# A change to a kernel

A Trainium2 kernel in raw Bass. Each change is traced through the code before it is run; then its result is given, and at the end why.

## The inputs

From the reference program:

~~~python
kernel_name = 'mk_xattn_ffn_d2_seqx_r8_d4d31c'
~~~

The reference program's inputs, by name, type and shape:

~~~text
x: float32 [16, 128, 128]
ctx_1024: float32 [16, 128, 128]
L0_xattn_Wq: float32 [128, 8]
L0_xattn_bq: float32 [8]
L0_xattn_Wout: float32 [128, 128]
L0_xattn_bout: float32 [128]
L0_ffn_fc1_A: float32 [32, 128, 64]
L0_ffn_fc1_B: float32 [32, 64, 512]
L0_ffn_fc2_A: float32 [32, 512, 64]
L0_ffn_fc2_B: float32 [32, 64, 128]
L0_ffn_fc1_logits: float32 [32]
L0_ffn_fc2_logits: float32 [32]
L1_xattn_Wq: float32 [128, 128]
L1_xattn_bq: float32 [128]
L1_xattn_Wk: float32 [128, 128]
L1_xattn_bk: float32 [128]
L1_xattn_Wv: float32 [128, 128]
L1_xattn_bv: float32 [128]
L1_xattn_Wo: float32 [128, 128]
L1_xattn_bo: float32 [128]
L1_ffn_w_r1: float32 [128, 32]
L1_ffn_b_r1: float32 [32]
L1_ffn_w_r2: float32 [32, 8]
L1_ffn_b_r2: float32 [8]
L1_ffn_w_h1: float32 [128, 32]
L1_ffn_b_h1: float32 [32]
L1_ffn_w_h2: float32 [32, 1]
L1_ffn_b_h2: float32 [1]
L1_ffn_expert_w1: float32 [8, 256, 64]
L1_ffn_expert_b1: float32 [8, 64]
L1_ffn_expert_w2: float32 [8, 64, 384]
L1_ffn_expert_b2: float32 [8, 384]
L1_ffn_w_s1: float32 [256, 64]
L1_ffn_b_s1: float32 [64]
L1_ffn_w_s2: float32 [64, 384]
L1_ffn_b_s2: float32 [384]
L1_ffn_shared_weight: float32 []
L1_ffn_w_f1: float32 [128, 256]
L1_ffn_b_f1: float32 [256]
L1_ffn_w_f2: float32 [256, 128]
L1_ffn_b_f2: float32 [128]
L1_ffn_integration_weight: float32 [128]
L1_ffn_mu: float32 [128]
~~~

## The kernel

This version passes the check below. Parts that the changes do not touch are left out, as marked.

~~~python
import numpy as np
import concourse.bass as bass
from concourse import mybir
from contextlib import ExitStack
B, S, D = 16, 128, 128
T = B * S
CH = 512
NCH = T // CH
BPC = CH // S
DH, HEADS = 8, 16
NF = S // 2 + 1
TOPK = int(2 * np.log(256))
PRIM, RANK, FF = 32, 64, 512
KC = PRIM * RANK // 128
FT = FF // 128
E, H, HT = 8, 64, 4
ITER = 2
EPS = 1e-5
NEG = -3.0e38
ORDER = (0, 7, 1, 2, 3, 4, 5, 6)
TILES = ((0, None), (1, 0), (1, 1), (2, 0), (2, 1), (3, 0), (3, 1))
NT = len(TILES)
PACK_A = [("wv", 128, D), ("wq8", 128, DH), ("bq8", 128, DH), ("log1", 128, PRIM), ("log2", 128, PRIM),
# ... lines 24 to 26 left out
VK = D + DH
VB = CH // VK
VG = -(-B // VB)
PACK_B = [("ew1", 128, 2 * E * H), ("ws1", 128, 4 * H), ("wq", 128, D),
# ... lines 31 to 36 left out
PACK_C = [("ew2", 128, HT * 3 * D), ("ws2", 128, 3 * D), ("eb2", 128, 3 * D)]
def columns(layout):
    at, out = 0, {}
    for name, rows, cols in layout:
        out[name] = (rows, at, cols)
        at += cols
    return out, at
def build(nc, d_xtok, d_xT, d_ctxT, d_packA, d_packB, d_packC, d_a1, d_b1, d_a2, d_b2, d_out):
    F, BF, U32 = mybir.dt.float32, mybir.dt.bfloat16, mybir.dt.uint32
    FR = mybir.dt.float32r
    ALU, ACT, AX = mybir.AluOpType, mybir.ActivationFunctionType, mybir.AxisListType
# ... lines 48 to 50 left out
    SCALE = 1.0 / float(np.sqrt(np.float32(D)))
    ctx = ExitStack()
    with ctx:
        def sb(name, shape, dt=F):
            return ctx.enter_context(nc.sbuf_tensor(name, shape, dt))
        sems = {}
        def sem(name):
            if name not in sems:
                sems[name] = ctx.enter_context(nc.semaphore(name))
            return sems[name]
        xtok_at = (nc.sbuf_base + 31) // 32 * 32
        xtok_f = sb("xtok", [128, B * D])
        xtok = xtok_f[:, :].rearrange("p (b d) -> p b d", b=B)
        xT = sb("xT", [128, T])
        ctxT_at = (nc.sbuf_base + 31) // 32 * 32
        ctxT = sb("ctxT", [128, T])
# ... lines 67 to 75 left out
        PIECE = KC * 128
        ring_at = nc.sbuf_base
        ring = sb("ring", [128, 5 * PIECE])
        def b1_piece(i):
            return ring[:, i * PIECE:(i + 1) * PIECE].rearrange("p (k n) -> p k n", n=FF)
        def a2_piece(f):
            at = (f + 4) % 5
            return ring[:, at * PIECE:(at + 1) * PIECE].rearrange("p (k n) -> p k n", k=KC)
        KP = PIECE // FF
        def A(name, a=0, b=None):
            r, at, n = colA[name]
            return pA[0:r, at + a:at + (n if b is None else b)]
        def W(name, a=0, b=None):
            r, at, n = colB[name]
            return pB[0:r, at + a:at + (n if b is None else b)]
        ps = ctx.enter_context(nc.psum_tensor("ps", [128, 8 * CH], F))
# ... lines 92 to 143 left out
        pT = att[:, 4].rearrange("p a (b k) -> p a b k", b=BPC)
        xi = sb("xi", [128, T])
        r1 = ctxT[0:33, 0:2 * CH].rearrange("p (a n) -> p a n", a=2)
        lg = sb("lg", [128, B, E])
# ... lines 148 to 176 left out
        def C(name):
            r, at, n = colC[name]
            return packC[0:r, at:at + n]
# ... lines 180 to 187 left out
        def placed(name, cols, at):
            return nc.alloc_sbuf_tensor_at(name, [128, cols], FR, offset=at)[:, :]
# ... lines 190 to 207 left out
        rr = ctxT[:, 3 * CH:4 * CH]
        res = xT
        def ck(c):
            return slice(c * CH, (c + 1) * CH)
        ident = A("ident")
        block = ctx.enter_context(nc.Block())
        def hid_bank(s, j):
            return bank[(1, 0, 5, 0, 5)[j] if s == 0 else (6, 7)[j % 2]]
        def vk_bank(g):
            return bank[2 + g % 2][:, 0:VB * VK].rearrange("p (b n) -> p b n", b=VB)
        STEPS = ITER * NCH
        ALPHA, BETA, GATE = 0, 1, 2
        def parts(s):
            return (BETA, GATE) if s < NCH else (BETA, ALPHA, GATE)
        def group(s, i):
            return 2 * s + i if s < NCH else 2 * NCH + 3 * (s - NCH) + i
        def group_of(s, part):
            return group(s, parts(s).index(part))
        def owner(n):
            s = next(r for r in range(STEPS) if n < group(r, len(parts(r))))
            return s, parts(s)[n - group(s, 0)]
        LAST = group(STEPS - 1, 2)
        def group_ps(n):
            return ps[:, (n % 2) * 3 * CH:(n % 2 + 1) * 3 * CH].rearrange("p (k n) -> p k n", k=3)
        HC = CH // 2
        def cut(i):
            return slice(i * HC, (i + 1) * HC)
        def refined(engine, n):
            engine.wait_ge(sem("xi") if n <= NCH else sem("res"), n if n <= NCH else n - NCH)
        def masked(s):
            return hm_odd if s % 2 else hm_even
        SLOTS = NCH + 2
        LN = {("ffn", 0): 0, ("ffn", 1): 1}
        for t in range(SLOTS):
            for which, c in (("att", t - 1), ("ffn", t + 2), ("rt", t - 2)):
                if 0 <= c < NCH:
                    LN[which, c] = len(LN)
        @block.sync
        def _(sp):
            for dst, src, name in ((pA[:, :], d_packA, "in_A"),
                                   (ctxT[:, 0:T // 2], d_ctxT[:, 0:T // 2], "in_ctx_0"),
                                   (ctxT[:, T // 2:T], d_ctxT[:, T // 2:T], "in_ctx_1"),
                                   (xtok[:, :, :], d_xtok, "in_xtok"), (xT[:, :], d_xT, "in_x"),
                                   (a1[:, :, :], d_a1, "in_a1")):
                sp.dma_start(dst, src).then_inc(sem(name), 16)
            for i in range(4):
                sp.dma_start(b1_piece(i), d_b1[:, i * KP:(i + 1) * KP, :]).then_inc(sem(f"in_b1_{i}"), 16)
            sp.dma_start(b2[:, :, :], d_b2).then_inc(sem("in_b2"), 16)
            for f in range(FT):
                if f:
                    sp.wait_ge(sem("w1_piece"), f)
                sp.dma_start(a2_piece(f), d_a2[:, :, f * 128:(f + 1) * 128]).then_inc(sem(f"in_a2_{f}"), 16)
            sp.dma_start(pB[:, :], d_packB).then_inc(sem("in_B"), 16)
            sp.dma_start(packC, d_packC).then_inc(sem("in_C"), 16)
            for c in range(NCH - 1):
                sp.wait_ge(sem("res"), c + 1)
                sp.dma_start(d_out[:, ck(c)], res[:, ck(c)]).then_inc(sem("out"), 16)
            for i in range(2):
                part = slice((NCH - 1) * CH + i * HC, (NCH - 1) * CH + (i + 1) * HC)
                sp.wait_ge(sem("res"), NCH + i)
                sp.dma_start(d_out[:, part], res[:, part]).then_inc(sem("out"), 16)
            sp.wait_ge(sem("out"), 16 * (NCH + 1))
        @block.gpsimd
        def _(pool):
            pool.memset(mhalf[:, :], -0.5).then_inc(sem("mhalf"), 1)
            pool.memset(ones[:, :], 1.0).then_inc(sem("ones"), 1)
            pool.wait_ge(sem("mhalf"), 1)
            pool.wait_ge(sem("veps"), 1)
            pool.tensor_tensor(rstd[:, :], veps[:, :], mhalf[:, :], ALU.pow).then_inc(sem("rstd"), 1)
            pool.wait_ge(sem("rstd"), 1)
            pool.wait_ge(sem("v_ps"), VG)
            pool.wait_ge(sem("k_ps"), NCH)
            pool.memset(r1[32:33, :, :], 1.0).then_inc(sem("r1one"), 1)
            pool.wait_ge(sem("r1one"), 1)
            for n in range(3 * NCH):
                pool.wait_ge(sem("lve"), n + 1)
                pool.tensor_tensor(lrs[:, n % 2, :], lve[:, n % 2, :], mhalf[:, 0:BPC], ALU.pow)\
                    .then_inc(sem("lrs"), 1)
        @block.scalar
        def _(act):
            act.wait_ge(sem("lgn"), 2)
            for i, n in enumerate(("log1", "log2")):
                act.activation(lg_e[:, i, :], A(n), ACT.Exp, bias=lg_n[:, i:i + 1],
                               accum_out=lg_n[:, 2 + i:3 + i]).then_inc(sem("lge"), 1)
            act.wait_ge(sem("cw_ps"), 1)
            act.activation(cw[:, :, :], bank[1][0:NF, 0:2 * D].rearrange("p (a d) -> p a d", a=2),
                           ACT.Copy).then_inc(sem("cw"), 1)
            act.wait_ge(sem("wvo_ps"), 1)
            act.activation(A("wv"), bank[6][:, 0:D], ACT.Copy).then_inc(sem("wvo"), 1)
            for g in range(VG):
                b0, nb = g * VB, min(VB, B - g * VB)
                act.wait_ge(sem("v_ps"), g + 1)
                act.wait_ge(sem("k8"), g + 1)
                act.activation(vtok[:, b0:b0 + nb, :], vk_bank(g)[:, 0:nb, 0:D], ACT.Copy)\
                    .then_inc(sem("v"), 1)
            for c in range(NCH):
                act.wait_ge(sem("k_ps"), c + 1)
                act.activation(kT[:, ck(c)], bank[6 + c % 2][:, :], ACT.Identity, bias=A("bk"))\
                    .then_inc(sem("k"), 1)
            act.wait_ge(sem("negmax"), 1)
            act.activation(ecor[:, 0, :], cor[:, 0, :], ACT.Exp, bias=red[:, 6:7]).then_inc(sem("ecor"), 1)
            act.wait_ge(sem("w1_ps"), 1)
            act.activation(w1[:, :], bank[6][:, :], ACT.Copy).then_inc(sem("w1"), 1)
            act.wait_ge(sem("y_ps"), 1)
            act.activation(yb[:, :], bank[4][:, 0:128], ACT.Identity, bias=A("bout")).then_inc(sem("yb"), 1)
            def ln_evac(which, c, dst):
                act.wait_ge(sem("zt_ps"), LN[which, c] + 1)
                act.activation(dst, bank[6][:, :], ACT.Copy).then_inc(sem("z"), 1)
            def z_ffn(c):
                if c >= 2:
                    act.wait_ge(sem("fh_ps"), FT * (c - 1))
                ln_evac("ffn", c, zT[:, c % 2, :])
            def z_att(c):
                if c >= 1:
                    act.wait_ge(sem("q_ps"), c)
                ln_evac("att", c, z3[:, :])
            def gelus(c, tiles):
                for f in tiles:
                    act.wait_ge(sem("fh_ps"), FT * c + f + 1)
                    if c >= 2:
                        act.wait_ge(sem("fo_ps"), c - 1)
                    act.activation(hB[:, c % 2, f, :], bank[2 + f % 2][:, :], ACT.Gelu_apprx_tanh)\
                        .then_inc(sem("fh"), 1)
            def q_evac(c):
                act.wait_ge(sem("q_ps"), c + 1)
                if c == 0:
                    act.wait_ge(sem("bqs"), 1)
                if c >= 2:
                    act.wait_ge(sem("s_ps"), c - 1)
                act.activation(qT[:, c % 2, :], bank[5][:, :], ACT.Identity, bias=bqs[:, 0:1], scale=SCALE)\
                    .then_inc(sem("q"), 1)
            def exps(c):
                act.wait_ge(sem("nmax"), c + 1)
                if c >= 2:
                    act.wait_ge(sem("pn"), c - 1)
                for j in range(BPC):
                    act.activation(prob[:, c % 2, j, :], bank[7][:, j * S:(j + 1) * S], ACT.Exp,
                                   bias=nmax[:, c % 2, j:j + 1], accum_out=psum_[:, c % 2, j:j + 1])\
                        .then_inc(sem("prob"), 1)
            def r1_gelu(c):
                act.wait_ge(sem("r1_ps"), c + 1)
                if c >= 2:
                    act.wait_ge(sem("lg_ps"), c - 1)
                act.activation(r1[0:32, c % 2, :], bank[4][0:32, :], ACT.Gelu, bias=W("br1"))\
                    .then_inc(sem("r1"), 1)
            def second_exp(c, n=1):
                act.wait_ge(sem("dl"), c + n)
                t = slice(c * BPC, (c + n) * BPC)
                act.activation(rt[:, 6, t], rt[:, 4, t], ACT.Exp).then_inc(sem("de"), 1)
            def expand_evac(c, ba, bb):
                for k in range(2):
                    act.wait_ge(sem("idx_ps"), 2 * c + k + 1)
                    act.activation(idx[:, c, k, :], bank[(ba, bb)[k]][:, :], ACT.Copy)\
                        .then_inc(sem("idx"), 1)
            def weights_evac(c, ba, bb):
                for k in range(2):
                    act.wait_ge(sem("c_ps"), 2 * c + k + 1)
                    act.activation(cb[:, c, k, :], bank[(ba, bb)[k]][:, :], ACT.Copy).then_inc(sem("cb"), 1)
# ... lines 366 to 399 left out
            for t in range(SLOTS):
# ... lines 401 to 434 left out
                if q:
                    ln_evac("rt", t - 2, xi[:, ck(t - 2)])
                if q:
                    r1_gelu(t - 2)
# ... lines 439 to 442 left out
            def state_high(s):
                c = s % NCH
                act.wait_ge(sem("hid_ps"), 5 * s)
                if s >= NCH:
                    act.wait_ge(sem("xi"), c + 1)
                act.activation(x_hi, xi[:, ck(c)], ACT.Copy).then_inc(sem("xhi"), 1)
                if s >= NCH:
                    act.wait_ge(sem("v1"), c + 1)
                    act.activation(v_hi, vT[:, ck(c)], ACT.Copy).then_inc(sem("vhi"), 1)
            def refine1(s):
                for j in range(2):
                    act.wait_ge(sem("f1_ps"), 2 * s + j + 1)
                    if s >= 1:
                        act.wait_ge(sem("f2_ps"), s)
                    act.activation(fh[:, j, :], bank[7 - j], ACT.Gelu, bias=W("bf1", j, j + 1))\
                        .then_inc(sem("fhg"), 1)
            def halt1(s):
                act.wait_ge(sem("h1_ps"), s + 1)
                if s >= 1:
                    act.wait_ge(sem("h2_ps"), s)
                    refined(act, s)
                act.activation(h1, bank[7], ACT.Gelu, bias=W("bh1")).then_inc(sem("h1f"), 1)
                act.activation(h1s, bank[7], ACT.Gelu, bias=W("bh1")).then_inc(sem("h1"), 1)
            def refine2(s):
                act.wait_ge(sem("f2_ps"), s + 1)
                if s >= 1:
                    refined(act, s)
                act.activation(rr, bank[7], ACT.Identity, bias=bfi[:, 0:1], scale=iwh[:, 0:1])\
                    .then_inc(sem("rr"), 1)
                act.wait_ge(sem("h2_ps"), s + 1)
                act.activation(th, bank[6], ACT.Tanh, bias=bh2h[:, 0:1], scale=0.5)\
                    .then_inc(sem("th"), 1)
            def squashed(s, part):
                n = group_of(s, part)
                if s >= 1:
                    act.wait_ge(sem("xn"), s)
                if part == BETA:
                    if s >= NCH:
                        act.wait_ge(sem("xi"), s % NCH + 1)
                    else:
                        act.wait_ge(sem("z"), LN["rt", s] + 1)
                    act.activation(ne, xi[:, ck(s % NCH)], ACT.Identity, bias=W("mu"), scale=-1.0)\
                        .then_inc(sem("ne"), 1)
                act.wait_ge(sem("part_ps"), n + 1)
                out = (al, bg[:, 0], bg[:, 1])[part]
                f, scale, bias = (ACT.Softplus, 1.0, W("bs2", BETA, BETA + 1)) if part == BETA else \
                    (ACT.Tanh, 0.5, bs2h[:, part:part + 1])
                act.activation(out[:, 0], group_ps(n)[:, 0], f, scale=scale, bias=bias).then_inc(sem("squash"), 1)
                act.activation(out[:, 1:3], group_ps(n)[:, 1:3], f, scale=scale).then_inc(sem("squash"), 1)
            def last_gate():
                n = group_of(STEPS - 1, GATE)
                for k in range(2):
                    act.wait_ge(sem("stream_ps"), k + 1)
                    act.activation(bg[:, 1, k], group_ps(n)[:, k, :], ACT.Tanh, scale=0.5,
                                   bias=0.0 if k else bs2h[:, GATE:GATE + 1]).then_inc(sem("stream"), 1)
                act.wait_ge(sem("stream_ps"), 3)
                for i in range(2):
                    act.activation(bg[:, 1, 2, cut(i)], group_ps(n)[:, 2, cut(i)], ACT.Tanh, scale=0.5)\
                        .then_inc(sem("stream"), 1)
            def last_hidden(i):
                act.wait_ge(sem("lf_ps"), 3 * i + 1)
                if i == 0:
                    act.wait_ge(sem("h2_ps"), STEPS - 1)
                act.activation(h1[0:32, cut(i)], bank[3 * i][0:32, 0:HC], ACT.Gelu, bias=W("bh1")[0:32])\
                    .then_inc(sem("lfh"), 1)
                for j in range(2):
                    act.wait_ge(sem("lf_ps"), 3 * i + j + 2)
                    act.activation(fh[:, j, cut(i)], bank[3 * i + j + 1][:, 0:HC], ACT.Gelu,
                                   bias=W("bf1", j, j + 1)).then_inc(sem("lfh"), 1)
            def last_halt(i):
                act.wait_ge(sem("lh2_ps"), i + 1)
                if i == 0:
                    act.wait_ge(sem("res"), NCH - 1)
                act.activation(th[:, cut(i)], bank[1 + i][:, 0:HC], ACT.Tanh, bias=bh2h[:, 0:1], scale=0.5)\
                    .then_inc(sem("lth"), 1)
            act.wait_ge(sem("consts"), 4)
            for s in range(STEPS):
                if s + 1 < STEPS:
                    hidden_gelus(s + 1)
                if s == 0:
                    second_exp(NCH - 2, 2)
                if s == 1:
                    weights_evac(NCH - 1, 7, 6)
                if s >= 2:
                    refine2(s - 2)
                squashed(s, BETA)
                if s + 2 < STEPS:
                    state_high(s + 2)
                if s >= 1:
                    refine1(s - 1)
                if s == 0:
                    expand_evac(NCH - 1, 7, 6)
                    weights_evac(NCH - 2, 7, 6)
                if s >= 1:
                    halt1(s - 1)
                squashed(s, parts(s)[1])
                if NCH <= s < STEPS - 1:
                    squashed(s, GATE)
            last_gate()
            refine2(STEPS - 2)
            for i in range(2):
                last_hidden(i)
            for i in range(2):
                last_halt(i)
        @block.vector
        def _(dve):
            chain = [0]
            def link(ins):
                chain[0] += 1
                ins.then_inc(sem("dve_chain"), 1)
                dve.wait_ge(sem("dve_chain"), chain[0])
            dve.wait_ge(sem("in_A"), 16)
            for i, n in enumerate(("log1", "log2")):
                dve.tensor_reduce(lg_n[:, i:i + 1], A(n), AX.X, ALU.max, negate=True)\
                    .then_inc(sem("lgn"), 1)
            dve.wait_ge(sem("bvo_ps"), 1)
            dve.tensor_tensor(bvo[:, :], bank[7][:, 0:1], A("bo"), ALU.add).then_inc(sem("bvo"), 1)
            for g in range(VG):
                b0, nb = g * VB, min(VB, B - g * VB)
                dve.wait_ge(sem("v_ps"), g + 1)
                dve.tensor_tensor(qk[:, 1, b0 * DH:(b0 + nb) * DH].rearrange("p (b c) -> p b c", c=DH),
                                  vk_bank(g)[:, 0:nb, D:VK],
                                  A("bq8").unsqueeze(1).to_broadcast([128, nb, DH]), ALU.add)\
                    .then_inc(sem("k8"), 1)
            dve.wait_ge(sem("in_xtok"), 16)
            for b in range(B):
                dve.bn_stats(st[:, b, :], xtok[:, b, :]).then_inc(sem("st"), 1)
            for b in range(B):
                dve.wait_ge(sem("st"), b + 1)
                dve.bn_aggr(mv[:, b, :], st[:, b, :]).then_inc(sem("mv"), 1)
            dve.wait_ge(sem("mv"), B)
            dve.tensor_scalar(veps[:, :], mv[:, :, 1], EPS, None, ALU.add).then_inc(sem("veps"), 1)
            dve.wait_ge(sem("lge"), 2)
            link(dve.reciprocal(lg_n[:, 4:6], lg_n[:, 2:4]))
            for i in range(2):
                for half in range(2):
                    p = slice(64 * half, 64 * half + 64)
                    dve.tensor_scalar(wcol[p, i, :], lg_e[p, i, half:PRIM:2], lg_n[p, 4 + i:5 + i], None,
                                      ALU.mult).then_inc(sem("wcol"), 1)
            dve.wait_ge(sem("wcol"), 4)
            dve.wait_ge(sem("in_a1"), 16)
            dve.tensor_tensor(a1[:, :, :], a1[:, :, :], wcol[:, 0, :].unsqueeze(2).to_broadcast([128, KC, D]),
                              ALU.mult).then_inc(sem("a1s"), 1)
            dve.wait_ge(sem("q8_ps"), 1)
            qps = bank[0][:, 0:128].rearrange("p (b c) -> p b c", c=DH)
            colsum = bank[0][:, 256:264].unsqueeze(1).to_broadcast([128, B, DH])
            mean = mv[:, :, 0:1].to_broadcast([128, B, DH])
            bq_b = A("bq8").unsqueeze(1).to_broadcast([128, B, DH])
            link(dve.tensor_tensor(qt[:, 0], colsum, mean, ALU.mult))
            link(dve.tensor_tensor(qt[:, 1], qps, qt[:, 0], ALU.subtract))
            dve.wait_ge(sem("rstd"), 1)
            link(dve.tensor_tensor(qt[:, 2], qt[:, 1], rstd[:, :].unsqueeze(2).to_broadcast([128, B, DH]),
                                   ALU.mult))
# ... lines 596 to 650 left out
            for c in range(NCH):
                xv = xT[:, ck(c)].rearrange("p (b h c) -> p b h c", b=BPC, h=HEADS)
                yv = yb[:, c * BPC * DH:(c + 1) * BPC * DH].rearrange("p (b c) -> p b c", b=BPC)\
                    .unsqueeze(2).to_broadcast([128, BPC, HEADS, DH])
# ... lines 655 to 667 left out
            def ln_scale(which, c):
                n = LN[which, c]
                t = bank[n % 2]
                dve.wait_ge(sem("lrs"), n + 1)
                if n >= 2:
                    dve.wait_ge(sem("zt_ps"), n - 1)
                for j in range(BPC):
                    dve.tensor_scalar(ztok[:, n % 2, j, :], t[:, j * D:(j + 1) * D], lmv[:, n % 2, j, 0:1],
                                      lrs[:, n % 2, j:j + 1], ALU.subtract, ALU.mult)\
                        .then_inc(sem("ztok"), 1)
            def ffn_add(c):
                dve.wait_ge(sem("fo_ps"), c + 1)
                dve.tensor_tensor(xT[:, ck(c)], bank[4][:, :], xT[:, ck(c)], ALU.add)\
                    .then_inc(sem("x2"), 1)
            def att_max(c):
                dve.wait_ge(sem("s_ps"), c + 1)
                dve.tensor_reduce(nmax[:, c % 2, :], bank[7][:, :].rearrange("p (b k) -> p b k", b=BPC),
                                  AX.X, ALU.max, negate=True).then_inc(sem("nmax"), 1)
            def att_norm(c):
                dve.wait_ge(sem("prob"), BPC * (c + 1))
                link(dve.reciprocal(prec[:, c % 2, :], psum_[:, c % 2, :]))
                if c >= 2:
                    dve.wait_ge(sem("pt_ps"), c - 1)
                dve.tensor_tensor(pn[:, c % 2], prob[:, c % 2],
                                  prec[:, c % 2, :].unsqueeze(2).to_broadcast([128, BPC, S]), ALU.mult)\
                    .then_inc(sem("pn"), 1)
            def att_pt(c):
                dve.wait_ge(sem("pt_ps"), c + 1)
                if c >= 2:
                    dve.wait_ge(sem("o_ps"), c - 1)
                dve.tensor_copy(pT[:, c % 2], bank[5][:, :].rearrange("p (b k) -> p b k", b=BPC))\
                    .then_inc(sem("pT"), 1)
            def att_add(c):
                dve.wait_ge(sem("o_ps"), c + 1)
                dve.scalar_tensor_tensor(xT[:, ck(c)], bank[7][:, :], bvo[:, 0:1], xT[:, ck(c)],
                                         ALU.add, ALU.add).then_inc(sem("x3"), 1)
            def route(c):
                t = slice(c * BPC, (c + 1) * BPC)
                iota = W("iota").unsqueeze(1).to_broadcast([128, BPC, E])
                def spread(i):
                    return rt[:, i, t].unsqueeze(2).to_broadcast([128, BPC, E])
# ... lines 709 to 725 left out
                link(dve.tensor_tensor(rt[:, 5, t], rt[:, 1, t], rt[:, 3, t], ALU.is_lt))
            def weigh(c, n=1):
                t = slice(c * BPC, (c + n) * BPC)
                pq, sq = pq_2[:, :, 0:n * BPC], sq_2[:, :, 0:n * BPC]
                dve.wait_ge(sem("de"), c + 1)
                link(dve.tensor_scalar(pq[:, 1, :], rt[:, 6, t], 1.0, None, ALU.add))
                link(dve.reciprocal(pq[:, 0, :], pq[:, 1, :]))
                link(dve.tensor_tensor(pq[:, 1, :], rt[:, 6, t], pq[:, 0, :], ALU.mult))
                link(dve.tensor_scalar(pq[:, :, :], pq[:, :, :], swc[:, 3:4], None, ALU.mult))
                link(dve.tensor_tensor(sq[:, :, :], pq[:, :, :],
                                       rt[:, 5, t].unsqueeze(1).to_broadcast([128, 2, n * BPC]), ALU.mult))
                link(dve.tensor_tensor(pq[:, :, :], pq[:, :, :], sq[:, :, :], ALU.subtract))
                for k in range(2):
                    dve.tensor_tensor(cf2[:, k, t], sq[:, k, :], pq[:, 1 - k, :], ALU.add)\
                        .then_inc(sem("cf2"), 1)
            def slot_masks(c):
                dve.wait_ge(sem("idx"), 2 * c + 2)
                for k in range(2):
                    p = slice(64 * k, 64 * k + 64)
                    dve.tensor_scalar(m72[p, ck(c)], idx[p, c, k, :], W("bias_expert")[p], None, ALU.is_equal)\
                        .then_inc(sem("m72"), 1)
            def kept(s, j):
                c = s % NCH
                dve.wait_ge(sem("hid"), HT * s + j + 1)
                if j == 1:
                    dve.wait_ge(sem("idx"), 2 * (c + 1))
                if s >= 1 or j == 3:
                    dve.wait_ge(sem("hlo"), HT * s + (0, -1, 2)[j - 1])
                dve.scalar_tensor_tensor(hm[j % 2], idx[:, c, :, :], W("tile_expert", j, j + 1),
                                         hid[:, j, :].unsqueeze(1).to_broadcast([128, 2, CH]),
                                         ALU.is_equal, ALU.mult).then_inc(sem("hm"), 1)
            def lower(s, j):
                out = masked(s)
                if j == 0:
                    dve.wait_ge(sem("hid"), HT * s + 1)
                    dve.wait_ge(sem("hhi_0"), s + 1)
                    if s >= 2:
                        dve.wait_ge(sem("part_ps"), group(s - 1, 0))
                if j:
                    i = slice(2 * j - 1, 2 * j + 1)
                    dve.wait_ge(sem("hm"), (HT - 1) * s + j)
                    dve.tensor_copy(out[:, 0, i, :], hm[j % 2]).then_inc(sem("hhi"), 1)
                    dve.wait_ge(sem("hhi"), (HT - 1) * s + j)
                    dve.tensor_tensor(out[:, 1, i, :], hm[j % 2], out[:, 0, i, :].bitcast(F), ALU.subtract)\
                        .then_inc(sem("hlo"), 1)
                else:
                    dve.tensor_tensor(out[:, 1, 0, :], hid[:, 0, :], out[:, 0, 0, :].bitcast(F), ALU.subtract)\
                        .then_inc(sem("hlo"), 1)
            def state_split(s):
                c = s % NCH
                if s >= 1:
                    dve.wait_ge(sem("hid_ps"), 5 * s)
                if s < 2:
                    dve.tensor_copy(x_hi, xi[:, ck(c)]).then_inc(sem("xhi"), 1)
                dve.wait_ge(sem("xhi"), s + 1)
                dve.tensor_tensor(x_lo, xi[:, ck(c)], x_hi.bitcast(F), ALU.subtract).then_inc(sem("xlo"), 1)
                if s >= NCH:
                    dve.wait_ge(sem("vhi"), c + 1)
                    dve.tensor_tensor(v_lo, vT[:, ck(c)], v_hi.bitcast(F), ALU.subtract).then_inc(sem("vlo"), 1)
            def hidden_masked(s, next_state):
                kept(s, 1)
                if s == 1:
                    weigh(NCH - 2, 2)
                kept(s, 2)
                lower(s, 0)
                lower(s, 1)
                kept(s, 3)
                lower(s, 2)
                if next_state:
                    state_split(s + 1)
                shared_halves(s)
                lower(s, 3)
            def shared_halves(s):
                dve.wait_ge(sem("hs"), s + 1)
                dve.wait_ge(sem("hsu"), s + 1)
                dve.tensor_tensor(hsh[64:128, s % 2, :], hs[64:128, :], hsh[64:128, s % 2, :].bitcast(F),
                                  ALU.subtract).then_inc(sem("hsl"), 1)
            ln_stats("ffn", 0)
            ln_scale("ffn", 0)
            def consts():
                dve.wait_ge(sem("in_B"), 16)
                dve.tensor_scalar(bqs[:, :], W("bq"), SCALE, None, ALU.mult).then_inc(sem("bqs"), 1)
                dve.tensor_scalar(iwh[:, :], W("iw"), 0.5, None, ALU.mult).then_inc(sem("consts"), 1)
                dve.tensor_scalar(bfi[:, :], W("bf2"), W("iw"), 0.5, ALU.mult, ALU.mult).then_inc(sem("consts"), 1)
                dve.tensor_scalar(bh2h[:, :], W("bh2"), 0.5, None, ALU.mult).then_inc(sem("consts"), 1)
                dve.tensor_copy(others[:, :], W("others")).then_inc(sem("others"), 1)
                dve.tensor_scalar(bs2h[:, :], W("bs2"), 0.5, None, ALU.mult).then_inc(sem("consts"), 1)
            def shared_share():
                dve.wait_ge(sem("swe"), 1)
                link(dve.tensor_scalar(swc[:, 1:2], swc[:, 0:1], 1.0, None, ALU.add))
                link(dve.reciprocal(swc[:, 2:3], swc[:, 1:2]))
                link(dve.tensor_scalar(swc[:, 3:4], swc[:, 2:3], -1.0, 1.0, ALU.mult, ALU.add))
            def bias_parts():
                dve.wait_ge(sem("in_C"), 16)
                bias, sel = C("eb2"), "sel_e"
                link(dve.tensor_copy(piece[:, 0, 0:3 * D], bias))
                link(dve.tensor_tensor(brem[:, 0:3 * D], bias, piece[:, 0, 0:3 * D], ALU.subtract))
                link(dve.tensor_copy(piece[:, 1, 0:3 * D], brem[:, 0:3 * D]))
                link(dve.tensor_tensor(brem[:, 3 * D:6 * D], brem[:, 0:3 * D], piece[:, 1, 0:3 * D],
                                       ALU.subtract))
                link(dve.tensor_copy(piece[:, 2, 0:3 * D], brem[:, 3 * D:6 * D]))
                link(dve.tensor_scalar(bp_e[:, :], piece[:, 0, 0:3 * D], W(sel, 0, 1), None, ALU.mult))
                link(dve.scalar_tensor_tensor(bp_e[:, :], piece[:, 1, 0:3 * D], W(sel, 1, 2), bp_e[:, :],
                                              ALU.mult, ALU.add))
                dve.scalar_tensor_tensor(bp_e[:, :], piece[:, 2, 0:3 * D], W(sel, 2, 3), bp_e[:, :],
                                         ALU.mult, ALU.add).then_inc(sem("bp"), 1)
            def weights_low():
                dve.wait_ge(sem("ew2_hi"), 2)
                dve.tensor_tensor(ew2_lo[:, :], C("ew2"), ew2_hi[:, :].bitcast(F), ALU.subtract)\
                    .then_inc(sem("ew2_lo"), 1)
                dve.tensor_tensor(ws2_lo[:, :], C("ws2"), ws2_hi[:, :].bitcast(F), ALU.subtract)\
                    .then_inc(sem("ew2_lo"), 1)
            consts()
            ln_stats("ffn", 1)
            ln_scale("ffn", 1)
            bias_parts()
            weights_low()
            for t in range(SLOTS):
                f, a, q, x = (0 <= t - i < NCH for i in range(4))
                if t + 2 < NCH:
                    ln_stats("ffn", t + 2)
                if q:
                    att_add(t - 2)
                if t + 2 < NCH:
                    ln_scale("ffn", t + 2)
                if x and not f:
                    slot_masks(t - 3)
                if q:
                    ln_stats("rt", t - 2)
                if t == SLOTS - 1:
                    kept(0, 1)
                    lower(0, 0)
                if a:
                    att_max(t - 1)
# ... lines 860 to 881 left out
                if t == 3:
                    dve.wait_ge(sem("z"), LN["rt", 0] + 1)
                    state_split(0)
                if f:
                    ln_stats("att", t)
# ... lines 887 to 892 left out
            kept(0, 3)
            state_split(1)
            lower(0, 2)
            shared_halves(0)
# ... lines 897 to 899 left out
            def last_factors():
                s, c = STEPS - 1, NCH - 1
                v = vT[:, ck(c)]
                def twice(a):
                    return a.unsqueeze(1).to_broadcast([128, 2, CH])
                dve.wait_ge(sem("part_ps"), group(s - 1, 2) + 1)
                link(dve.scalar_tensor_tensor(last_w[:, 0, 1:3], cb[:, c], 0.5, twice(v), ALU.mult, ALU.mult))
                link(dve.tensor_scalar(last_w[:, 0, 0], v, swc[:, 2:3], 0.5, ALU.mult, ALU.mult))
                dve.wait_ge(sem("ne"), s + 1)
                link(dve.tensor_tensor(last_w[:, 1, 1:3], cb[:, c], twice(ne), ALU.mult))
                link(dve.tensor_scalar(last_w[:, 1, 0], ne, swc[:, 2:3], None, ALU.mult))
            def stepped(s):
                c, it2 = s % NCH, s >= NCH
                x, v = xi[:, ck(c)], vT[:, ck(c)]
                def thrice(a):
                    return a.unsqueeze(1).to_broadcast([128, 3, CH])
                if s == STEPS - 1:
                    dve.wait_ge(sem("squash"), 2 * group_of(s, BETA) + 2)
                    link(dve.tensor_tensor(bg[:, 0], bg[:, 0], last_w[:, 1], ALU.mult))
                    dve.wait_ge(sem("squash"), 2 * group_of(s, ALPHA) + 2)
                    link(dve.scalar_tensor_tensor(al, al, 1.0, last_w[:, 0], ALU.add, ALU.mult))
                    link(dve.tensor_tensor(al, al, bg[:, 0], ALU.add))
                    return
                dve.wait_ge(sem("ne"), s + 1)
                dve.wait_ge(sem("squash"), 2 * group_of(s, BETA) + 2)
                if it2:
                    link(dve.tensor_tensor(bg[:, 0], bg[:, 0], thrice(ne), ALU.mult))
                    dve.wait_ge(sem("squash"), 2 * group_of(s, ALPHA) + 2)
                    link(dve.scalar_tensor_tensor(al, al, 1.0, thrice(v), ALU.add, ALU.mult))
                    link(dve.scalar_tensor_tensor(al, al, 0.5, bg[:, 0], ALU.mult, ALU.add))
                    link(dve.tensor_tensor(al[:, 1:3], al[:, 1:3], cb[:, c], ALU.mult))
                    dve.wait_ge(sem("squash"), 2 * group_of(s, GATE) + 2)
                    link(dve.scalar_tensor_tensor(bg[:, 1], bg[:, 1], 1.0, al, ALU.add, ALU.mult))
                    both = bg[:, 1]
                    link(dve.scalar_tensor_tensor(both[:, 0], both[:, 0], swc[:, 2:3], both[:, 1],
                                                  ALU.mult, ALU.add))
                    link(dve.tensor_tensor(both[:, 0], both[:, 0], both[:, 2], ALU.add))
                else:
                    dve.wait_ge(sem("squash"), 2 * group_of(s, GATE) + 2)
                    dve.wait_ge(sem("cb"), 2 * (c + 1))
                    link(dve.tensor_tensor(bg[:, 0, 1:3], bg[:, 0, 1:3], cb[:, c], ALU.mult))
                    link(dve.scalar_tensor_tensor(bg[:, 1], bg[:, 1], 1.0, bg[:, 0], ALU.add, ALU.mult))
                    link(dve.scalar_tensor_tensor(bg[:, :, 0], bg[:, :, 0], swc[:, 2:3], bg[:, :, 1],
                                                  ALU.mult, ALU.add))
                    link(dve.tensor_tensor(bg[:, :, 0], bg[:, :, 0], bg[:, :, 2], ALU.add))
                    dve.tensor_tensor(v, bg[:, 0, 0], ne, ALU.mult).then_inc(sem("v1"), 1)
                    link(dve.tensor_tensor(bg[:, 1, 0], bg[:, 1, 0], ne, ALU.mult))
                if s >= 1:
                    dve.wait_ge(sem("h1_ps"), s)
                dve.scalar_tensor_tensor(xn, bg[:, 1, 0], 0.05, x, ALU.mult, ALU.add).then_inc(sem("xn"), 1)
            def last_stepped():
                s = STEPS - 1
                x, g = xi[:, ck(s % NCH)], bg[:, 1]
                for k in range(2):
                    dve.wait_ge(sem("stream"), k + 1)
                    link(dve.scalar_tensor_tensor(g[:, k], g[:, k], 1.0, al[:, k], ALU.add, ALU.mult))
                    link(dve.scalar_tensor_tensor(g[:, 0], g[:, k], 0.05, g[:, 0] if k else x, ALU.mult, ALU.add))
                dve.wait_ge(sem("h1_ps"), s)
                for i in range(2):
                    dve.wait_ge(sem("stream"), 3 + i)
                    link(dve.scalar_tensor_tensor(g[:, 2, cut(i)], g[:, 2, cut(i)], 1.0, al[:, 2, cut(i)],
                                                  ALU.add, ALU.mult))
                    dve.scalar_tensor_tensor(xn[:, cut(i)], g[:, 2, cut(i)], 0.05, g[:, 0, cut(i)],
                                             ALU.mult, ALU.add).then_inc(sem("xn"), 1)
            def last_refine():
                c = (NCH - 1) * CH
                for i in range(2):
                    dve.wait_ge(sem("lth"), i + 1)
                    link(dve.tensor_scalar(th[:, cut(i)], th[:, cut(i)], 1.0, iwh[:, 0:1], ALU.add, ALU.mult))
                for i in range(2):
                    out = slice(c + i * HC, c + (i + 1) * HC)
                    dve.wait_ge(sem("lf2_ps"), i + 1)
                    link(dve.scalar_tensor_tensor(rr[:, cut(i)], bank[3 * i][:, 0:HC], W("bf2"), th[:, cut(i)],
                                                  ALU.add, ALU.mult))
                    dve.tensor_tensor(res[:, out], xT[:, out], rr[:, cut(i)], ALU.add).then_inc(sem("res"), 1)
            def refine(s):
                c = s % NCH
                dve.wait_ge(sem("rr"), s + 1)
                dve.wait_ge(sem("th"), s + 1)
                link(dve.scalar_tensor_tensor(rr, th, 1.0, rr, ALU.add, ALU.mult))
                if s < NCH:
                    dve.tensor_tensor(xi[:, ck(c)], xi[:, ck(c)], rr, ALU.add).then_inc(sem("xi"), 1)
                    dve.wait_ge(sem("xi"), s + 1)
                    link(dve.tensor_tensor(xT[:, ck(c)], xT[:, ck(c)], xi[:, ck(c)], ALU.add))
                else:
                    dve.tensor_tensor(res[:, ck(c)], xT[:, ck(c)], rr, ALU.add).then_inc(sem("res"), 1)
            def state_next_split(s):
                dve.wait_ge(sem("xn"), s + 1)
                if s >= 1:
                    refined(dve, s)
                dve.tensor_copy(xn_hi, xn).then_inc(sem("xnhi"), 1)
                dve.wait_ge(sem("xnhi"), s + 1)
                dve.tensor_tensor(xn_lo, xn, xn_hi.bitcast(F), ALU.subtract).then_inc(sem("xnlo"), 1)
            def halt_low(s):
                dve.wait_ge(sem("h1"), s + 1)
                dve.tensor_tensor(h1s[32:64, :], h1[32:64, :], h1s[32:64, :].bitcast(F), ALU.subtract)\
                    .then_inc(sem("h1lo"), 1)
            for s in range(STEPS):
                if s >= 1:
                    stepped(s - 1)
                if s >= 2:
                    refine(s - 2)
                if s >= 1:
                    state_next_split(s - 1)
                if s + 1 < STEPS:
                    hidden_masked(s + 1, s + 2 < STEPS)
                if s == STEPS - 1:
                    last_factors()
                if s >= 1:
                    halt_low(s - 1)
                if s == 0:
                    slot_masks(NCH - 1)
            stepped(STEPS - 1)
            last_stepped()
            refine(STEPS - 2)
            last_refine()
        @block.tensor
        def _(pe):
            def mm(out, lhsT, rhs, start=True, stop=True):
                return pe.matmul(out, lhsT, rhs, start=start, stop=stop)
            pe.wait_ge(sem("ones"), 1)
            pe.wait_ge(sem("in_A"), 16)
            mm(bank[1][0:NF, 0:D], A("cl"), A("wout"))
            mm(bank[1][0:NF, D:2 * D], A("sl"), A("wout")).then_inc(sem("cw_ps"), 1)
            mm(bank[0][:, 256:264], ones[:, :], A("wq8"))
            mm(bank[6][:, 0:D], A("wv"), A("wo")).then_inc(sem("wvo_ps"), 1)
            mm(bank[7][:, 0:1], A("wo"), A("bv")).then_inc(sem("bvo_ps"), 1)
            pe.wait_ge(sem("wvo"), 1)
            pe.wait_ge(sem("in_ctx_0"), 16)
            for g in range(VG):
                if g * VB + VB > B // 2:
                    pe.wait_ge(sem("in_ctx_1"), 16)
                if g >= 2:
                    pe.wait_ge(sem("v"), g - 1)
                    pe.wait_ge(sem("k8"), g - 1)
                for j in range(min(VB, B - g * VB)):
                    b = g * VB + j
                    last = mm(vk_bank(g)[:, j, :], ctxT[:, b * S:(b + 1) * S],
                              pA[:, colA["wv"][1]:colA["wv"][1] + VK])
                last.then_inc(sem("v_ps"), 1)
            for c in range(NCH):
                if c >= 2:
                    pe.wait_ge(sem("k"), c - 1)
                if c == 1:
                    pe.wait_ge(sem("bvo"), 1)
                mm(bank[6 + c % 2][:, :], A("wk"), ctxT[:, ck(c)]).then_inc(sem("k_ps"), 1)
            pe.wait_ge(sem("in_x"), 16)
            for b in range(B):
                last = mm(bank[0][:, b * DH:(b + 1) * DH], xT[:, b * S:(b + 1) * S], A("wq8"))
            last.then_inc(sem("q8_ps"), 1)
            def compose_w1(i):
                pe.wait_ge(sem(f"in_b1_{i}"), 16)
                for k in range(i * KP, (i + 1) * KP):
                    last = mm(bank[6][:, :], a1[:, k, :], b1_piece(i)[:, k % KP, :],
                              start=k == 0, stop=k == KC - 1)
                last.then_inc(sem("w1_ps" if i == KC // KP - 1 else "w1_piece"), 1)
# ... lines 1056 to 1072 left out
            def compose_w2(f):
                pe.wait_ge(sem(f"in_a2_{f}"), 16)
                for k in range(KC):
                    last = mm(bank[7][:, f * D:(f + 1) * D], a2_piece(f)[:, k, :], b2[:, k, :],
                              start=k == 0, stop=k == KC - 1)
                if f == FT - 1:
                    last.then_inc(sem("w2_ps"), 1)
            def ln_tok(which, c, ready):
                n = LN[which, c]
                pe.wait_ge(sem(ready), c + 1)
                if n >= 2:
                    pe.wait_ge(sem("ztok"), BPC * (n - 1))
                for j in range(BPC):
                    t = c * BPC + j
                    last = pe.transpose(bank[n % 2][:, j * 128:(j + 1) * 128], xT[:, t * 128:(t + 1) * 128],
                                        ident)
                last.then_inc(sem("tok_ps"), 1)
            FILL = {("att", 0): 5, ("att", 1): 4, ("att", 2): 9, ("rt", 2): 2, ("rt", 3): 14}
            def busy(n, out):
                for _ in range(n):
                    pe.wait_ge(sem("ew2_hi"), 1)
                    mm(out, ew2_hi[:, 0:D], ew2_hi[:, 0:CH])
            def ln_zt(which, c):
                n = LN[which, c]
                if n == 0:
                    pe.wait_ge(sem("w1"), 1)
                else:
                    pe.wait_ge(sem("z"), n)
                busy(FILL.get((which, c), 0), bank[6])
                pe.wait_ge(sem("ztok"), BPC * (n + 1))
                for j in range(BPC):
                    last = pe.transpose(bank[6][:, j * 128:(j + 1) * 128], ztok[:, n % 2, j, :], ident)
                last.then_inc(sem("zt_ps"), 1)
            def ffn_up(c, tiles):
                pe.wait_ge(sem("z"), LN["ffn", c] + 1)
                for f in tiles:
                    n = FT * c + f
                    if n >= 2:
                        pe.wait_ge(sem("fh"), n - 1)
                    mm(bank[2 + f % 2][:, :], w1[:, f * 128:(f + 1) * 128], zT[:, c % 2, :])\
                        .then_inc(sem("fh_ps"), 1)
            def ffn_down(c, tiles):
                if c >= 1:
                    pe.wait_ge(sem("x2"), c)
                if c >= 3:
                    pe.wait_ge(sem("lg"), c - 2)
                for f in tiles:
                    pe.wait_ge(sem("fh"), FT * c + f + 1)
                    last = mm(bank[4][:, :], w2[:, f, :], hB[:, c % 2, f, :],
                              start=f == 0, stop=f == FT - 1)
                if f == FT - 1:
                    last.then_inc(sem("fo_ps"), 1)
            def q_proj(c):
                pe.wait_ge(sem("z"), LN["att", c] + 1)
                if c >= 1:
                    pe.wait_ge(sem("pT"), c)
                mm(bank[5][:, :], W("wq"), z3[:, :]).then_inc(sem("q_ps"), 1)
            def scores(c):
                pe.wait_ge(sem("q"), c + 1)
                if c >= 1:
                    pe.wait_ge(sem("x3"), c)
                for j in range(BPC):
                    b = c * BPC + j
                    last = mm(bank[7][:, j * S:(j + 1) * S], qT[:, c % 2, j * S:(j + 1) * S],
                              kT[:, b * S:(b + 1) * S])
                last.then_inc(sem("s_ps"), 1)
            def probs_t(c):
                pe.wait_ge(sem("pn"), c + 1)
                for j in range(BPC):
                    last = pe.transpose(bank[5][:, j * S:(j + 1) * S], pn[:, c % 2, j, :], ident)
                last.then_inc(sem("pt_ps"), 1)
            def att_v(c):
                pe.wait_ge(sem("pT"), c + 1)
                for j in range(BPC):
                    b = c * BPC + j
                    last = mm(bank[7][:, j * S:(j + 1) * S], vtok[:, b, :], pT[:, c % 2, j, :])
                last.then_inc(sem("o_ps"), 1)
            def router1(c):
                pe.wait_ge(sem("z"), LN["rt", c] + 1)
                pe.wait_ge(sem("x2"), min(c + 3, NCH))
                if c >= 1:
                    pe.wait_ge(sem("lg"), c)
                mm(bank[4][0:32, :], W("wr1"), xi[:, ck(c)]).then_inc(sem("r1_ps"), 1)
            def router2(c):
                pe.wait_ge(sem("r1"), c + 1)
                for j in range(BPC):
                    last = mm(bank[4][:, j * E:(j + 1) * E], r1[:, c % 2, j * 128:(j + 1) * 128], W("wr2"))
                last.then_inc(sem("lg_ps"), 1)
            def expand(c, ba, bb):
                pe.wait_ge(sem("tif"), 2 * c + 2)
                for k in range(2):
                    for j in range(BPC):
                        t = c * BPC + j
                        last = pe.transpose(bank[(ba, bb)[k]][:, j * 128:(j + 1) * 128],
                                            tif[:, t, k:k + 1].to_broadcast([128, 128]), ident)
                    last.then_inc(sem("idx_ps"), 1)
            def expand_weights(c, ba, bb):
                pe.wait_ge(sem("cf2"), 2 * (min(c, NCH - 2) + 1))
                for k in range(2):
                    pe.wait_ge(sem("idx"), 2 * c + k + 1)
                    for j in range(BPC):
                        t = c * BPC + j
                        last = pe.transpose(bank[(ba, bb)[k]][:, j * 128:(j + 1) * 128],
                                            cf2[:, k, t:t + 1].to_broadcast([128, 128]), ident)
                    last.then_inc(sem("c_ps"), 1)
            def hidden(s, tiles=range(HT + 1)):
# ... lines 1179 to 1183 left out
                for j in tiles:
# ... lines 1185 to 1199 left out
                    if j == 0:
                        pe.wait_ge(sem("others"), 1)
                        pe.wait_ge(sem("m72"), 2 * (c + 1))
                        mm(out, others[:, :], m72[:, ck(c)], stop=False)
                    mm(out, w1x_hi[:, w], x_hi, start=j > 0, stop=False)
                    mm(out, w1x_lo[:, w], x_hi, start=False, stop=False)
# ... lines 1206 to 1294 left out
            def controls(s, part, before=None, between=None):
# ... lines 1296 to 1301 left out
                h = hsh[:, s % 2, :]
                rows_last = part == BETA
                def weights(w, j):
                    return w[:, j * 3 * D + part * D:j * 3 * D + (part + 1) * D]
                def shared(first):
                    pe.wait_ge(sem("hsl"), s + 1)
                    last = mm(sh, ws2_hi[:, o], h, start=first, stop=not first)
                    if n == LAST:
                        last.then_inc(sem("stream_ps"), 1)
                def row_tiles(first):
# ... lines 1312 to 1314 left out
                    w_hi, w_lo = weights(ew2_hi, 0), weights(ew2_lo, 0)
                    mm(lo, bp_e[top, o], m72[top, ck(c)], start=first, stop=False)
                    mm(hi, bp_e[bot, o], m72[bot, ck(c)], start=first, stop=False)
                    mm(lo, w_hi[top, :], m[top, 0, 0, :], start=False, stop=False)
                    mm(hi, w_hi[bot, :], m[bot, 0, 0, :], start=False, stop=False)
# ... lines 1320 to 1360 left out
            def halt_a(s):
                pe.wait_ge(sem("fhg"), 2 * s + 1)
                mm(bank[7], wh1_hi, xn_hi, stop=False)
                mm(bank[7], wh1_lo, xn_hi, start=False, stop=False)
                mm(bank[7], wh1_hi, xn_lo, start=False).then_inc(sem("h1_ps"), 1)
# ... lines 1366 to 1377 left out
            for s in range(STEPS):
# ... lines 1379 to 1382 left out
                def weights_3():
                    pe.wait_ge(sem("hid"), 3 * HT)
                    pe.wait_ge(sem("hsu"), 3)
                    expand_weights(NCH - 1, 7, 6)
                def weights_2():
                    pe.wait_ge(sem("idx"), 2 * NCH)
                    expand_weights(NCH - 2, 7, 6)
                def refinement():
                    refine_a(s - 1)
                def halt():
                    halt_a(s - 1)
                controls(s, BETA, between=weights_3 if s == 1 else None)
                if s == 0:
                    pe.wait_ge(sem("hid"), 2 * HT)
# ... lines 1397 to 1420 left out
def kernel(**inputs):
# ... lines 1422 to 1425 left out
    def col(a, rows=128):
        return np.ascontiguousarray(a.reshape(-1, rows).T)
    def rep(a):
        return np.ascontiguousarray(np.broadcast_to(a.reshape(1, -1), (128, a.size)))
# ... lines 1430 to 1443 left out
    def thrice(a, starts):
        out = np.zeros((128, a.shape[1]), f32)
        for start in starts:
            for q in range(3):
                out[start + q * a.shape[0]:start + (q + 1) * a.shape[0]] = a
        return out
    def halves(a):
        return np.concatenate([a, a], axis=-1)
# ... lines 1452 to 1454 left out
    parts.update(
# ... lines 1456 to 1460 left out
        wh1=np.tile(x("w_h1"), (1, 4)), wh1f=x("w_h1"), bh1=np.tile(col(x("b_h1"), 32), (4, 1)),
# ... lines 1462 to 1471 left out
    def pack(layout):
        at, total = columns(layout)
        out = np.zeros((128, total), f32)
        for name, (rows, a, cols) in at.items():
            out[0:rows, a:a + cols] = parts[name]
        return out
    def rows(a):
        return np.ascontiguousarray(a.reshape(KC, 128, -1).transpose(1, 0, 2))
    arrays = {
        "xtok": np.ascontiguousarray(g["x"].transpose(1, 0, 2)),
        "xT": np.ascontiguousarray(g["x"].transpose(2, 0, 1).reshape(D, T)),
        "ctxT": np.ascontiguousarray(g["ctx_1024"].transpose(2, 0, 1).reshape(D, T)),
        "packA": pack(PACK_A), "packB": pack(PACK_B), "packC": pack(PACK_C),
# ... lines 1485 to 1491 left out
    args = [nc.dram_tensor(k, a.shape, mybir.dt.from_np(a.dtype), kind="ExternalInput").ap()
            for k, a in arrays.items()]
    out = nc.dram_tensor("outT", (D, T), mybir.dt.float32, kind="ExternalOutput").ap()
# ... lines 1495 to 1499 left out
~~~

## The check

Each version is built for the chip and then run in the instruction-level simulator with its race detector on. The run must end, and the outputs must be finite and agree with the reference within bounds. A version can fail by a data race, a semaphore race, a deadlock, NaN or inf, wrong values, a read of memory that it has not written, or a refusal by the build. The simulator fills memory that was never written with NaN and refuses most reads of bytes that still belong to an earlier tile.

## Change 1, to the kernel above

~~~diff
--- before.py
+++ after.py
@@ -283,6 +283,9 @@
                 pool.wait_ge(sem("lve"), n + 1)
                 pool.tensor_tensor(lrs[:, n % 2, :], lve[:, n % 2, :], mhalf[:, 0:BPC], ALU.pow)\
                     .then_inc(sem("lrs"), 1)
+            for s in range(NCH):
+                pool.wait_ge(sem("xi"), s + 1)
+                pool.dma_start(xT[:, ck(s)], xi[:, ck(s)], accum_op=ALU.add).then_inc(sem(f"xsum_{s}"), 16)
         @block.scalar
         def _(act):
             act.wait_ge(sem("lgn"), 2)
@@ -525,9 +528,9 @@
                     weights_evac(NCH - 1, 7, 6)
                 if s >= 2:
                     refine2(s - 2)
-                squashed(s, BETA)
                 if s + 2 < STEPS:
                     state_high(s + 2)
+                squashed(s, BETA)
                 if s >= 1:
                     refine1(s - 1)
                 if s == 0:
@@ -787,12 +790,12 @@
                 if s == 1:
                     weigh(NCH - 2, 2)
                 kept(s, 2)
+                if next_state:
+                    state_split(s + 1)
                 lower(s, 0)
                 lower(s, 1)
                 kept(s, 3)
                 lower(s, 2)
-                if next_state:
-                    state_split(s + 1)
                 shared_halves(s)
                 lower(s, 3)
             def shared_halves(s):
@@ -966,6 +969,7 @@
                 for i in range(2):
                     dve.wait_ge(sem("lth"), i + 1)
                     link(dve.tensor_scalar(th[:, cut(i)], th[:, cut(i)], 1.0, iwh[:, 0:1], ALU.add, ALU.mult))
+                dve.wait_ge(sem(f"xsum_{NCH - 1}"), 16)
                 for i in range(2):
                     out = slice(c + i * HC, c + (i + 1) * HC)
                     dve.wait_ge(sem("lf2_ps"), i + 1)
@@ -979,9 +983,8 @@
                 link(dve.scalar_tensor_tensor(rr, th, 1.0, rr, ALU.add, ALU.mult))
                 if s < NCH:
                     dve.tensor_tensor(xi[:, ck(c)], xi[:, ck(c)], rr, ALU.add).then_inc(sem("xi"), 1)
-                    dve.wait_ge(sem("xi"), s + 1)
-                    link(dve.tensor_tensor(xT[:, ck(c)], xT[:, ck(c)], xi[:, ck(c)], ALU.add))
                 else:
+                    dve.wait_ge(sem(f"xsum_{c}"), 16)
                     dve.tensor_tensor(res[:, ck(c)], xT[:, ck(c)], rr, ALU.add).then_inc(sem("res"), 1)
             def state_next_split(s):
                 dve.wait_ge(sem("xn"), s + 1)
~~~

### Trace

1. Hunks.
   - Pool gains four `pool.dma_start(xT[:, ck(s)], xi[:, ck(s)], accum_op=ALU.add)`, each after `xi` >= s+1, incrementing the new `xsum_0..3` by 16.
   - Scalar: `state_high(s + 2)` now precedes `squashed(s, BETA)`. It touches x_hi, v_hi, `xhi`, `vhi`.
   - Vector: `state_split(s + 1)` moves ahead of `lower(s, 0)`. It touches x_lo, v_lo.
   - `last_refine` gains a wait on `xsum_3`.
   - `refine` loses its `xi` wait and its vector add into xT; its res branch gains a wait on `xsum_{c}`.

2. Operand legality. Both sides are SBUF, `[128, 512]` fp32, partitions from dim 0, with contiguous 2 KiB rows. The Trainium skill's DMA page ties accumulation to the GpSimd queue, and `pool` is that queue. No cast or PSUM is involved, and each destination element is named once. The operand closes as legal.

3. Does anything race with the accumulate's read-modify-write of xT? The latest earlier writers, `ffn_add` and `att_add`, are vector work from the slot loop. PE reads xT in `ln_tok("rt", c)`; after that come router and hidden work on the resulting xi, all ahead of the `xi` increment for that chunk. After the change the next accesses are:
   - refine(4), (5), (6), with c = 0, 1, 2, behind `dve.wait_ge(sem(f"xsum_{c}"), 16)`;
   - `last_refine`, c = 3, behind `xsum_{NCH - 1}`.

   res aliases xT, so the write of res is also behind these waits, and SP's store waits on `res`. The same page warns that nothing holds the bytes during an accumulate and that only the full 16 means landed. Each chunk has its own semaphore, waited to 16, so two transfers cannot fill one count.

4. Is xi stable while the DMA reads it? `refine` writes `xi[:, ck(c)]` only for s < NCH, once per chunk, and its increment is what Pool waits for. Later printed uses (`state_high`, `squashed`, `state_split`, `stepped`, `last_stepped`) only read it. The sum is the same xT + xi.

5. Which vector reads of xi lost cover with the removed wait? The vector page says program order alone does not make a same-engine read-after-write safe, so each is followed.
   - `state_split(s)`, s >= 4, waits `xhi` >= s+1, and `state_high` raised that only after `act.wait_ge(sem("xi"), c + 1)`.
   - `stepped(s)`, s >= 4, waits `ne` >= s+1, raised after the same kind of `xi` wait in `squashed`.
   - `last_stepped`, s = 7, follows `stepped(7)`; `last_factors` waited `ne` >= 8, behind `xi` >= 4.

   rr's later writer, `refine2(s+1)`, waits `refined(act, s+1)`, which is `xi` >= s+1 for the first chunks. These orders survive.

6. Can the earlier `state_high` block Scalar?
   - s = 0: `state_high(2)` needs `hid_ps` >= 10, meaning hidden(0) and hidden(1). `hidden_gelus(1)` already stands before it, though its body is left out. There is no `xi` wait.
   - s = 2: `state_high(4)` needs `xi` >= 1. Vector trip 2 runs stepped(1), fed by Scalar's trip 1, then refine(0), fed by refine2(0), which stands earlier in Scalar's trip 2. `v1` >= 1 came from stepped(0).
   - s = 5: `state_high(7)` needs `xi` >= 4 and `v1` >= 4. refine(3) follows stepped(4), and refine2(3) is already issued.

   None of these needs `squashed(s, BETA)`, which is now later.

7. Can the earlier `state_split` block Vector? In trip s it waits `hid_ps` 5(s+2) and `xhi` s+3.
   - Trip 0: `xhi` 3 comes from `state_high(2)`; `de`, needed by `weigh`, is raised earlier by `second_exp`.
   - Trip 1: `state_high(3)` stands after `weights_evac(3)`, which needs PE inside controls(1, BETA). That consumes step 1's halves, finished in vector trip 0, not lower(2, ·).
   - Trip 5: `xhi` 8 needs refine(3), already past in that trip.

   No cycle is found. The bodies of `controls` and `hidden` are partly left out and are not guessed at.

8. Are x_hi and x_lo overwritten too soon? `hid_ps` >= 5S means PE finished with the previous step's halves, and hidden needed x_lo, so the subtraction reading x_hi has finished. Is xi chunk 3 complete for `state_high(3)`? Scalar's own `r1_gelu(3)` waited `r1_ps` >= 4, which PE raised after `z` of rt 3. Both close. `hm` keeps its kept/lower order.

9. Pool end. The `lve` loop finishes in the slot phase, before any `xi` increment, so the DMA loop is reachable. All four completions are waited before the final outputs.

10. Weighing. The riskiest new access is the accumulate into xT, which is also res; `dve.wait_ge(sem(f"xsum_{c}"), 16)` and its twin in `last_refine` close it. The remaining doubt lies in unseen bodies. The forecast is a pass.

Verdict before the run: it passes the check (chance of passing: 83 in 100).

### Result

The version passed the check. It also gave the right result on a Trainium2 chip.

## Why change 1 passed

A near version failed with a semaphore race:

~~~text
SemaphoreRace: DVE (I-1789) waits for semaphore $130 xsum >= 16, which can be met by Pool (I-135) (incremented it to 16) and also by Pool (I-141) (incremented it to 64): on hardware the wait may pass after either.
~~~

From that version to this one:

~~~diff
--- before.py
+++ after.py
@@ -286,5 +286,5 @@
             for s in range(NCH):
                 pool.wait_ge(sem("xi"), s + 1)
-                pool.dma_start(xT[:, ck(s)], xi[:, ck(s)], accum_op=ALU.add).then_inc(sem("xsum"), 16)
+                pool.dma_start(xT[:, ck(s)], xi[:, ck(s)], accum_op=ALU.add).then_inc(sem(f"xsum_{s}"), 16)
         @block.scalar
         def _(act):
@@ -970,5 +970,5 @@
                     dve.wait_ge(sem("lth"), i + 1)
                     link(dve.tensor_scalar(th[:, cut(i)], th[:, cut(i)], 1.0, iwh[:, 0:1], ALU.add, ALU.mult))
-                dve.wait_ge(sem("xsum"), 16 * NCH)
+                dve.wait_ge(sem(f"xsum_{NCH - 1}"), 16)
                 for i in range(2):
                     out = slice(c + i * HC, c + (i + 1) * HC)
@@ -985,5 +985,5 @@
                     dve.tensor_tensor(xi[:, ck(c)], xi[:, ck(c)], rr, ALU.add).then_inc(sem("xi"), 1)
                 else:
-                    dve.wait_ge(sem("xsum"), 16 * (c + 1))
+                    dve.wait_ge(sem(f"xsum_{c}"), 16)
                     dve.tensor_tensor(res[:, ck(c)], xT[:, ck(c)], rr, ALU.add).then_inc(sem("res"), 1)
             def state_next_split(s):
~~~

The easiest place to break is the count behind vector's first use of the summed chunk. Pool issues four accumulating DMAs, waiting only on `pool.wait_ge(sem("xi"), s + 1)` between them and never on an earlier DMA's completion, so several may be in flight together. The Trainium skill's DMA page says engines finish independently, and that a later DMA's increments can fill the count of an earlier one on a shared semaphore.

The near version shared `xsum`. The message names DVE I-1789 waiting for `xsum` >= 16, met by Pool I-135 at 16 and also by Pool I-141 at 64. I-135 and I-141 are likely the first and fourth transfers, and the wait the one in `refine(4)`, whose target was `16 * (c + 1)` with c = 0. The rule comes from the message and agrees with that page.

Here `.then_inc(sem(f"xsum_{s}"), 16)` gives each transfer its own semaphore, incremented once. `dve.wait_ge(sem(f"xsum_{c}"), 16)` for c = 0 to 2, and `xsum_{NCH - 1}` in `last_refine`, need the full 16 from one transfer. Only then is xT read and res, the same bytes, written.

The reordered `state_high` and `state_split` still wait on `xhi`, `hid_ps`, `xi` and `v1`; the passing run shows no deadlock on them.

The trace in hindsight. The forecast was right. Step 3 decided it: each chunk has its own semaphore waited to 16, so "two transfers cannot fill one count", which is exactly what the near version lacked. Step 5 has one false claim: "`stepped(s)`, s >= 4, waits `ne` >= s+1". The printed `stepped` returns for s = 7 before that wait, so it holds for s = 4, 5 and 6; for s = 7 the wait for 8 is in `last_factors`, as the same step goes on to say. Its conclusion stands.

Steps 6 to 8 rest partly on left-out bodies of `hidden`, `hidden_gelus` and `controls`, and step 9 on `ln_stats`. The passing run settles the doubt about a cycle through them, and the given chip result shows a right output there.

To carry over. When a vector add is replaced by several accumulating DMAs that may be in flight together, check that each has its own completion semaphore, or that every increment which a wait on a shared one does not count is ordered after that wait or after the increments that it counts, and that every later access to the bytes it sums into is ordered after its completion, here by a wait that counts its full 16.
